# A change to a kernel

A Trainium2 kernel in raw Bass. Each change is traced through the code before it is run; then its result is given, and at the end why.

## The inputs

From the reference program:

~~~python
kernel_name = 'mk_gnn_resnorm_d2_gnn_r8_10e588'
~~~

The reference program's inputs, by name, type and shape:

~~~text
x: float32 [2500, 256]
src: int32 [82500]
dst: int32 [82500]
edge_type_8: int32 [82500]
edge_weight1: float32 [82500, 1]
L0_gnn_basis: float32 [2, 8, 256, 256]
L0_gnn_coeff: float32 [2, 8, 8]
L0_gnn_bias: float32 [2, 256]
L1_gnn_W_in: float32 [256, 256]
L1_gnn_b_in: float32 [256]
L1_gnn_W_agg: float32 [3, 256, 256]
L1_gnn_W_self: float32 [3, 256, 256]
L1_gnn_b_hid: float32 [3, 256]
L1_gnn_W_out: float32 [256, 256]
L1_gnn_b_out: float32 [256]
~~~

## The kernel

This version passes the check below. Parts that the changes do not touch are left out, as marked.

~~~python
from contextlib import ExitStack
import concourse.bass as bass
from concourse import mybir
F32 = mybir.dt.float32
BF16 = mybir.dt.bfloat16
F32R = mybir.dt.float32r
U8 = mybir.dt.uint8
F16 = mybir.dt.float16
I32 = mybir.dt.int32
ALU = mybir.AluOpType
ACT = mybir.ActivationFunctionType
AX = mybir.AxisListType.X
N = 2500
D = 256
E = 82500
R = 8
# ... lines 17 to 19 left out
NA = 215
# ... lines 21 to 24 left out
NB = 320
NS = 8 * NB
JB = 20
PB = 125
CH = 500
NC = 5
NG = 16
SP_TILES = [64 + 51 * j for j in range(12)]
ACT_SPANS = ([(16, 102)] + [(90 + 82 * j, 184 + 82 * j) for j in range(6)], [(24, 150), (138, 262), (410, 500), (488, 585)])
ACT_TILES = [tile for spans in ACT_SPANS for _, tile in spans]
ACT_FIRST = (0, len(ACT_SPANS[0]))
BY_ROWS = {l * T + tile for l in range(2) for tile in SP_TILES + [tile for _, tile in ACT_SPANS[l]]}
# ... lines 37 to 39 left out
NSS = 8
AHEAD = 6
NR = 8
# ... lines 43 to 47 left out
NP = 4
NV = 6
# ... lines 50 to 53 left out
LOW = N - 128
def edge_rows(t):
    return 128 if t < T - 1 else LASTP
def apply_plan():
    plan = ({}, {})
    for l in range(2):
        for g in range(NW):
# ... lines 61 to 63 left out
            first, by = (41, 1) if l == 0 and g == 0 else (end + 4, 2) if g < NW - 2 else (end + 3, 1)
            for k in range(10 if l == 0 else 14 if g < NW - 2 else 11):
                tile = end + 2 + (k + 1) // 2 if l == 0 and g == NW - 2 else first + by * k
# ... lines 67 to 88 left out
SP_ROWS = row_plan([(SP_TILES[j - 1] - ROW_LEAD if j else 2, tile) for j, tile in enumerate(SP_TILES)])
ACT_ROWS = [row_plan(spans) for spans in ACT_SPANS]
POOLED = [n for n in range(2 * T) if n not in BY_ROWS]
PLACE = {n: p for p, n in enumerate(POOLED)}
# ... lines 93 to 99 stand in the diff
D_SUM = {300 + 28 * c: c for c in range(NC)}
A_LOAD = {min(TW * g + 20, T - 1): g for g in range(NW)}
def unit_plan():
    plan = {}
    for gi in range(LASTG):
        first, by = (92 + 60 * gi, 6) if gi < 8 else (572, 3) if gi == 8 else (602, 2)
        for u in range(2 * NC):
            plan.setdefault(first + by * u, []).append((gi, u // 2, u % 2))
# ... lines 108 to 114 stand in the diff
def block_of(gi, c, i):
    if gi < 9:
        return 10 * gi + 2 * c + i
    return 90 + c if gi < LASTG else 95 + LAST_CV.index((c, i))
# ... lines 119 to 121 left out
UNIT_TILE = {unit_of(gi_, c_, mo_): t_ for t_, us in UNITS.items() for gi_, c_, mo_ in us}
BLOCKS_AT = {}
for t_, us in UNITS.items():
# ... lines 125 to 127 left out
def take(e, sem, v=1):
    e.wait_ge(sem, v)
    e.sem_clear(sem)
def program(nc, x, ramp, ramp_col, src_rows, srcT, dstT, etT, wT, large, small, basis, coeff, bias, W_in, b_in, W_agg, W_self,
            b_rows, W_out, b_out, out):
    def dram(name, shape, dt=F32):
        return nc.dram_tensor(name, shape, dt, kind="Internal").ap()
    H1 = dram("H1", (N + 1, D))
    X1 = dram("X1", (N, D))
# ... lines 137 to 143 stand in the diff
        def sem(name):
            return ctx.enter_context(nc.semaphore(name))
        size = {F32: 4, I32: 4, BF16: 2, F16: 2, U8: 1}
        def lay(reg, *items):
            off, got = 0, []
            for shape, dt in items:
                n = 1
                for s in shape:
                    n *= s
                nb = (n * size[dt] + 31) // 32 * 32
                assert off + nb <= reg.shape[1] * 4, (shape, off + nb)
                v = reg[:, off // 4:(off + nb) // 4]
                v = (v if dt == F32 else v.bitcast(dt))[:, 0:n]
                if len(shape) == 2:
                    v = v.rearrange("p (a b) -> p a b", b=shape[1])
                elif len(shape) == 3:
                    v = v.rearrange("p (a b c) -> p a b c", b=shape[1], c=shape[2])
                got.append(v)
                off += nb
            return got
        wts = sb("wts", [128, 8, 2, 256], F32)
        idn = sb("idn", [128, 128], F32)
        onef = sb("onef", [128, 128], F32)
        iot = sb("iot", [128, 128], F32)
        iotN = sb("iotN", [128, NB], F16)
# ... lines 169 to 186 left out
        ba2 = sb("ba2", [128, NA], F32)
        ba2i = sb("ba2i", [128, NA], I32)
# ... lines 189 to 194 left out
        degb = sb("degb", [128, N], F32)
        rdc = sb("rdc", [128, JB], F32)
        hT = sb("hT", [128, 2, N], F32)
        GS = ei[:, 0:512].bitcast(F32).rearrange("p (s f) -> p s f", f=256)
        GS8 = ei[:, 0:512].bitcast(U8).rearrange("p (s f) -> p s f", f=4 * D)
        GA = di[:, 0:512].bitcast(F32).rearrange("p (s f) -> p s f", f=256)
        GA8 = di[:, 0:512].bitcast(U8).rearrange("p (s f) -> p s f", f=4 * D)
        row_at = ei[0:len(SP_TILES) + len(ACT_TILES), 512:640]
        mask = sb("mask", [128, NW], F32)
        df, sf, aq, offf, rowf = lay(hT[:, :, :].rearrange("p k n -> p (k n)"), *[((T,), F32)] * 3, ((NA,), F32), ((NB,), F32))
        with ExitStack() as inner:
            RX = inner.enter_context(nc.sbuf_tensor("RX", [128, 13808], F32))
            RY = inner.enter_context(nc.sbuf_tensor("RY", [128, 20480], F32))
# ... lines 208 to 217 stand in the diff
        with ExitStack() as inner:
            sagg = inner.enter_context(nc.sbuf_tensor("sagg", [128, 2, N], F32))
            D8 = inner.enter_context(nc.sbuf_tensor("D8", [128, 2, N + 12], U8))
# ... lines 221 to 226 stand in the diff
        Ah = [AhG[0:PB, h, :, :] for h in range(HALVES)] + [AhS[0:PB, h, :, :] for h in range(2 * NC - HALVES)]
        Ar = sb("Ar", [128, NR, CH], F32R)
        hs = sb("hs", [128, JB, 2, 256], F32R)
        agT = sb("agT", [128, 2, 2, CH], F32)
# ... lines 231 to 233 left out
        bank = [ctx.enter_context(nc.psum_tensor(f"bank{i}", [128, 512], F32)) for i in range(8)]
        s_src0, s_src, s_dst, s_et, s_wgt, s_base, s_bas0, s_bas1, s_wts = (
            sem("s_" + n) for n in ("src0", "src", "dst", "et", "wgt", "base", "bas0", "bas1", "wts"))
        s_iota, s_prep, s_idn, s_zero, s_chk, s_red, s_flag = (
            sem("s_" + n) for n in ("iota", "prep", "idn", "zero", "chk", "red", "flag"))
        s_land = [sem(f"s_land{i}") for i in range(NG)]
        s_ix, s_at = sem("s_ix"), sem("s_at")
        s_row, s_rowA = [sem("s_row0"), sem("s_row1")], [sem("s_rowA0"), sem("s_rowA1")]
        s_sel, s_sum = sem("s_sel"), sem("s_sum")
        s_za = sem("s_za")
        s_zrow, s_fixi, s_fixh, s_fixm, s_fixc = (sem("s_" + n) for n in ("zrow", "fixi", "fixh", "fixm", "fixc"))
        s_clear, s_carry1, s_prod, s_pg = sem("s_clear"), sem("s_carry1"), sem("s_prod"), sem("s_pg")
        s_hw, s_h1w, s_h1 = sem("s_hw"), sem("s_h1w"), sem("s_h1")
        s_xw = [sem("s_xw0"), sem("s_xw1")]
        s_res, s_bn, s_std, s_rec, s_x1, s_x1d = (sem("s_" + n) for n in ("res", "bn", "std", "rec", "x1", "x1d"))
# ... lines 249 to 255 stand in the diff
        s_part, s_acc, s_half, s_own, s_ownd, s_owns, s_fin = (
            sem("s_" + n) for n in ("part", "acc", "half", "own", "ownd", "owns", "fin"))
        s_ah = [sem(f"s_ah{h}") for h in range(2 * NC)]
        s_node, s_hi, s_lo = sem("s_node"), sem("s_hi"), sem("s_lo")
        s_arP, s_arA, s_arD, s_agg, s_mean, s_relu = (sem("s_" + n) for n in ("arP", "arA", "arD", "agg", "mean", "relu"))
        s_x1b = [sem(f"s_x1b{i}") for i in range(4)]
        s_bias, s_out, s_y = sem("s_bias"), sem("s_outp"), sem("s_y")
        s_o, s_po, s_od = sem("s_o"), sem("s_po"), [sem(f"s_od{i}") for i in range(4)]
        (k_start, k_own, k_ix, k_rows, k_prod, k_z, k_x, k_tr, k_ht, k_mm, k_cp, k_row, k_st, k_back, k_y, k_bn, k_sq, k_gather, k_xd, k_md) = (
            sem("k_" + n) for n in ("start", "own", "ix", "rows", "prod", "z", "x", "tr", "ht", "mm", "cp", "row", "st", "back",
# ... lines 266 to 276 left out
        def act_setup(e):
            e.dma_start(si[:, 0:FIRST], srcT[:, 0:FIRST]).then_inc(s_src0, 16)
            e.dma_start(si[:, FIRST:T], srcT[:, FIRST:T]).then_inc(s_src, 16)
            e.dma_start(ba2i[:, :], small.to_broadcast([128, NA])).then_inc(s_base, 16)
            e.dma_start(bai[:, :], large.to_broadcast([128, NW])).then_inc(s_base, 16)
            e.dma_start(ip[:, :], ramp_col).then_inc(s_iota, 16)
            e.dma_start(rowf, ramp.to_broadcast([128, NB])).then_inc(s_iota, 16)
# ... lines 284 to 286 left out
        def rows_of(e, n, table, index):
            t, slot = n % T, PLACE[n] % NG
            k = edge_rows(t)
            e.indirect_dma_start(G[0:k, slot, :], None, table, bass.IndirectOffsetOnAxis(ap=index[0:k, t:t + 1], axis=0)).then_inc(
# ... lines 291 to 295 left out
        def dve_setup(e):
            e.memset(eps[:, :], EPS)
            e.memset(zero[:, :], 0.0).then_inc(s_zero, 1)
            e.memset(h1w[:, 0, :], 0.0).then_inc(s_zero, 1)
            e.wait_ge(s_base, 32)
            e.tensor_copy(ba[:, :], bai[:, :]).then_inc(s_prep, 1)
            e.tensor_copy(ba2[:, :], ba2i[:, :]).then_inc(s_prep, 1)
            e.wait_ge(s_prep, 2)
            e.tensor_scalar(ba[:, :], ba[:, :], float(N - 128), None, ALU.min).then_inc(s_prep, 1)
            e.tensor_scalar(pd2[:, 0:1], ba2[:, NA - 1:NA], -1.0, float(N), ALU.mult, ALU.add).then_inc(s_prep, 1)
            e.wait_ge(s_prep, 4)
            e.memset(ba[:, 0:1], 0.0).then_inc(s_prep, 1)
            e.memset(ba[:, NW - 1:NW], float(N - 128)).then_inc(s_prep, 1)
            e.memset(ba2[:, 0:1], 0.0).then_inc(s_prep, 1)
            nf = (NW - 1) * SW
            e.wait_ge(s_prep, 7)
            e.tensor_tensor(offf[:, 0:nf].rearrange("p (w t) -> p w t", t=SW), ba2[:, 0:nf].rearrange("p (w t) -> p w t", t=SW),
                            ba[:, 0:NW - 1].unsqueeze(2).to_broadcast([128, NW - 1, SW]), ALU.subtract).then_inc(s_prep, 1)
            e.tensor_scalar(offf[:, nf:NA], ba2[:, nf:NA], ba[:, NW - 1:NW], None, ALU.subtract).then_inc(s_prep, 1)
            e.tensor_tensor(pd1[:, 1:NW], ba[:, 1:NW], ba[:, 0:NW - 1], ALU.subtract).then_inc(s_prep, 1)
            e.tensor_tensor(pd2[:, 1:NA], ba2[:, 1:NA], ba2[:, 0:NA - 1], ALU.subtract).then_inc(s_prep, 1)
            e.wait_ge(s_dst, 16)
            e.tensor_copy(df, di[:, :]).then_inc(s_prep, 1)
            e.wait_ge(s_prep, 12)
            e.tensor_tensor(c1[:, :].rearrange("p (w t) -> p w t", t=TA), df.rearrange("p (w t) -> p w t", t=TA),
                            ba2[:, :].unsqueeze(2).to_broadcast([128, NA, TA]), ALU.subtract).then_inc(s_prep, 1)
            e.tensor_tensor(aq[:, 0:T - 1], df[:, 1:T], df[:, 0:T - 1], ALU.subtract).then_inc(s_prep, 1)
# ... lines 323 to 328 left out
            e.wait_ge(s_prep, 14)
            for n, (s_, _) in enumerate(low):
                e.tensor_reduce(chk[:, n:n + 1], s_, AX, ALU.min).then_inc(s_prep, 1)
            for n, (s_, _) in enumerate(high):
                e.tensor_reduce(chk[:, 5 + n:6 + n], s_, AX, ALU.max).then_inc(s_prep, 1)
            e.wait_ge(s_prep, 23)
            for n, (_, v) in enumerate(low):
                e.tensor_scalar(chk[:, n:n + 1], chk[:, n:n + 1], -1.0, float(v), ALU.mult, ALU.add).then_inc(s_prep, 1)
            for n, (_, v) in enumerate(high):
                e.tensor_scalar(chk[:, 5 + n:6 + n], chk[:, 5 + n:6 + n], float(-v), None, ALU.add).then_inc(s_prep, 1)
            e.wait_ge(s_prep, 32)
            e.tensor_reduce(chk[:, 9:10], chk[:, 0:9], AX, ALU.max).then_inc(s_chk, 1)
            e.wait_ge(s_et, 16)
            e.scalar_tensor_tensor(c2[:, :], ei[:, :], 16.0, c1[:, :], ALU.mult, ALU.add).then_inc(s_prep, 1)
            e.wait_ge(s_red, 1)
            e.tensor_reduce(chk[0:1, 10:11], bank[0][0:1, 0:128], AX, ALU.max).then_inc(s_prep, 1)
            e.wait_ge(s_prep, 34)
# ... lines 346 to 348 left out
            e.wait_ge(s_chk, 1)
            e.matmul(bank[0][0:1, 0:128], chk[:, 9:10], idn[:, :], start=True, stop=True).then_inc(s_red, 1)
        def row_base(e, ap, top):
            return e.value_load(ap, min_val=0, max_val=top)
# ... lines 353 to 359 stand in the diff
            e.wait_ge(s_prep, 40)
            e.tensor_scalar(mask[:, 0:NW - 1], pd1[:, 1:NW], 0.0, None, ALU.is_lt).then_inc(s_mask, 1)
            e.memset(mask[:, NW - 1:NW], 1.0).then_inc(s_mask, 1)
        def pool_fast(e):
# ... lines 364 to 376 left out
            e.wait_ge(s_ad, 16 * NA)
# ... lines 378 to 386 left out
        def dve_weight(e, i):
            if i < 48 or i >= 59:
                l, i_, W, r0 = (0, i, W1, WPE) if i < 48 else (1, i - 59, W2, 0)
# ... lines 390 to 401 left out
                if b == 0:
                    e.tensor_scalar(part, bas[l][:, b, :, :], c, None, ALU.mult).then_inc(s_chore, 1)
                else:
                    e.scalar_tensor_tensor(part if b < 7 else o, bas[l][:, b, :, :], c, part, ALU.mult, ALU.add).then_inc(s_chore, 1)
# ... lines 406 to 412 left out
            if i == 49:
                e.tensor_scalar(aq, sf, float(NB), None, ALU.is_ge).then_inc(s_chore, 1)
            elif i < 56:
                e.scalar_tensor_tensor(aq, sf, float(NB * (i - 48)), aq, ALU.is_ge, ALU.add).then_inc(s_chore, 1)
            elif i == 56:
                e.scalar_tensor_tensor(c1[:, :], c1[:, :], 8.0, aq, ALU.mult, ALU.add).then_inc(s_chore, 1)
            elif i == 57:
                e.scalar_tensor_tensor(bcol[:, :], aq, float(-NB), sf, ALU.mult, ALU.add).then_inc(s_chore, 1)
# ... lines 421 to 423 left out
        def dve_counts(e, a):
            for u in range(0 if a == 0 else a + 2, min(T, a + 3)):
# ... lines 426 to 429 left out
                if u % TA == 0 and u > 0:
                    w = u // TA
                    e.tensor_scalar(Mp[:, w % 4, :], iotN[:, 0:128], pd2[:, w:w + 1], None, ALU.is_equal)
                e.tensor_scalar(Mr[:, u % NSL, :], iotN[:, 0:128], c1[:, u:u + 1], None, ALU.is_equal)
                e.tensor_scalar(Nr[:, u % NSL, :], iotN[:, :], bcol[:, u:u + 1], None, ALU.is_equal).then_inc(s_hot, 1)
        def dve_ones(e):
            e.wait_ge(s_cnt, T)
            e.memset(Mr[:, 0, :], 1.0).then_inc(s_ones, 1)
        def dve_degree(e, c):
# ... lines 439 to 446 stand in the diff
            b = own_bank(u)[:, 0:CH]
            e.wait_ge(s_dmax, c + 1)
            e.wait_ge(s_own, u + 1)
            e.scalar_tensor_tensor(b, b, bT[:, 2 + mo:3 + mo], dg, ALU.add, ALU.mult).then_inc(s_ownd, 1)
# ... lines 451 to 453 left out
        def dve_low(e, g):
# ... lines 455 to 457 left out
            e.scalar_tensor_tensor(hsP[:, g % NP, 1, :], post_bank(g)[:, 0:256], mask[:, g:g + 1], hsP[:, g % NP, 0, :].bitcast(F32),
                                   ALU.mult, ALU.subtract).then_inc(s_lo0, 1)
        def dve_unit(e, gi, c, mo):
            q, o = unit_of(gi, c, mo), sagg[:, mo, c * CH:(c + 1) * CH]
            e.wait_ge(s_part, q + 1)
            if gi == 0:
                e.tensor_copy(o, unit_bank(q)[:, 0:CH]).then_inc(s_acc, 1)
            else:
                e.wait_ge(s_acc, q - 2 * NC + 1)
                if c < 4 and UNIT_TILE[q] > OWN_TILES[2 * c + mo]:
                    e.wait_ge(s_owns, 2 * c + mo + 1)
                e.tensor_tensor(o, unit_bank(q)[:, 0:CH], o, ALU.add).then_inc(s_acc, 1)
        def dve_final(e, u):
# ... lines 471 to 476 left out
            e.tensor_tensor(agT[:, c % 2, mo, :], final_bank(u)[:, 0:CH], sagg[:, mo, c * CH:(c + 1) * CH], ALU.add).then_inc(s_fin, 1)
        def dve_post(e, l, g, k):
            s, gg = g % 2, l * NW + g
            if l == 0 and k == 9:
# ... lines 481 to 485 left out
                e.tensor_tensor(hw[:, s, :], Pg[:, s, :], b1[:, :], ALU.add).then_inc(s_hw, 1)
            if l == 1 and k == 9:
# ... lines 488 to 492 left out
                e.tensor_tensor(hw[:, s, :], Pg[:, s, :], b2[:, :], ALU.add).then_inc(s_hw, 1)
                e.wait_ge(s_xw[s], 16 * (g // 2 + 1))
                e.wait_ge(s_hw, gg + 1)
                e.tensor_tensor(hw[:, s, :], hw[:, s, :], xw[:, s, :], ALU.add).then_inc(s_res, 1)
                e.wait_ge(s_res, g + 1)
                e.bn_stats(st[:, s, :], hw[:, s, :]).then_inc(s_bn, 1)
                e.wait_ge(s_bn, 2 * g + 1)
                e.bn_aggr(sm[:, s, 0:2], st[:, s, :]).then_inc(s_bn, 1)
            if l == 1 and k == 10:
                e.wait_ge(s_std, g + 1)
                e.reciprocal(sm[:, s, 3:4], sm[:, s, 2:3]).then_inc(s_rec, 1)
# ... lines 504 to 510 left out
                e.tensor_scalar(h1w[:, s, :], hw[:, s, :], sm[:, s, 0:1], sm[:, s, 3:4], ALU.subtract, ALU.mult).then_inc(s_x1, 1)
            if l == 1 and k == 13:
                dve_low(e, g)
        def dve_carry1(e, l, g):
# ... lines 515 to 517 left out
            e.tensor_scalar(Ew[:, s, :], iot[:, :], pd1[:, g:g + 1], None, ALU.is_equal).then_inc(s_carry1, 1)
        def dve_add(e, l, w):
            g, wi = divmod(w, SW)
            wg = l * NA + w
            r = row_base(e, off[0:1, w:w + 1], 127)
            o = ZA[:, g % 2, :, bass.ds(r, 16)]
# ... lines 524 to 529 left out
        def dve_select(e, v):
# ... lines 531 to 535 left out
            e.tensor_scalar(S[:, v % NSS, :], iot[:, :], c2[:, u:u + 1], wgt[:, u:u + 1], ALU.is_equal, ALU.mult).then_inc(s_sel, 1)
        def dve_fix_indices(e):
            e.wait_ge(s_chore, NCH)
            e.tensor_scalar(lowm, sf[:, 0:FIX], float(LOW), None, ALU.is_lt).then_inc(s_fixi, 1)
            e.tensor_scalar(srcB, sf[:, 0:FIX], float(-LOW), None, ALU.add).then_inc(s_fixi, 1)
            e.wait_ge(s_fixi, 1)
            e.scalar_tensor_tensor(idxf, sf[:, 0:FIX], float(-N), lowm, ALU.add, ALU.mult).then_inc(s_fixi, 1)
            e.wait_ge(s_fixi, 3)
            e.tensor_scalar(siF, idxf, float(N), None, ALU.add).then_inc(s_fixi, 1)
        def dve_layer(e, l):
            for t in range(T + (TAIL if l == 0 else 2)):
# ... lines 547 to 549 left out
                if l == 0 and t == 8:
                    e.wait_ge(s_ix, 16)
                    e.tensor_scalar(row_at, row_at, 4 * D, None, ALU.mult).then_inc(s_at, 1)
# ... lines 553 to 573 left out
                        dve_counts(e, a)
                if l == 1:
                    for gi, c, mo in UNITS.get(t - 1, []):
                        dve_unit(e, gi, c, mo)
                    if t == 264:
# ... lines 579 to 585 stand in the diff
        def act_diag(e, m_):
            if m_ == 0:
                e.wait_ge(s_idn, 1)
                e.wait_ge(s_bas0, 32)
            if m_ >= 8:
                e.wait_ge(s_w1p, m_ - 7)
            e.activation(diag[m_ % 8], idn[:, :], ACT.Copy, scale=cf[:, m_:m_ + 1]).then_inc(s_diag, 1)
        def act_weight(e, n):
# ... lines 594 to 596 left out
            if b == 7:
                e.wait_ge(s_w1p, n + 1)
                e.copy(W1[:, :, r * 256:(r + 1) * 256], bank[6 + r % 2][:, :].rearrange("p (k o) -> p k o", o=256)).then_inc(s_w1c, 1)
        def act_clear(e, l, g, k):
            gg = l * NW + g
            if gg > 1:
# ... lines 603 to 615 stand in the diff
            e.copy(Aw8[:, w % 4, :], bank[6 + w % 2][:, 0:NB]).then_inc(s_aw8, 1)
# ... lines 617 to 623 stand in the diff
            return bank[5 if q < 2 * NC * 9 else 5 + q % 2]
        def own_bank(u):
            return bank[7] if u < 2 * NC - 2 else bank[9 - u]
        def own_acc(u):
            return NU if u > 7 else sum(len(UNITS[t]) for t in UNITS if t <= OWN_TILES[u])
        def final_bank(u):
            return bank[(6, 7, 5, 2, 3, 4, 5, 2, 3, 4)[u]]
        def act_block(e, n):
# ... lines 632 to 641 left out
            e.copy(ArP[:, n % NV, :], A8[:, g % NP, c * CH:(c + 1) * CH]).then_inc(s_cv, 1)
        def act_degree(e, b):
            q = b // 5
            if b == 0:
# ... lines 646 to 653 stand in the diff
            s, gg = g % 2, l * NW + g
            if k == 7:
                if gg > 1:
                    e.wait_ge(s_hw, gg - 1)
                e.wait_ge(s_prod, gg + 1)
                e.copy(Pg[:, s, :], bank[0][:, 0:256]).then_inc(s_pg, 1)
            if l == 0 and k == 9:
# ... lines 661 to 665 left out
                e.activation(h1w[:, s, :], hw[:, s, :], ACT.Relu).then_inc(s_h1w, 1)
# ... lines 667 to 669 left out
            if l == 1 and k == 11:
# ... lines 671 to 673 left out
                e.copy(xT[:, s, :], post_bank(g)[:, 0:256]).then_inc(s_xT, 1)
            if l == 1 and k == 12:
# ... lines 676 to 678 left out
                e.activation(hwn[:, s, 0:128], post_bank(g)[:, 256:384], ACT.Identity, bias=bT[:, 0:1])
                e.activation(hwn[:, s, 128:256], post_bank(g)[:, 384:512], ACT.Identity, bias=bT[:, 1:2]).then_inc(s_hwin, 1)
                r = row_base(e, bai[0:1, g:g + 1], N - 128)
# ... lines 682 to 684 left out
                e.copy(hT[:, :, bass.ds(r, 128)], hwn[:, s, :].rearrange("p (k n) -> p k n", n=128)).then_inc(s_put, 1)
# ... lines 686 to 692 left out
        def act_fix(e, w):
# ... lines 694 to 696 left out
            e.copy(Cs[:, w % 2, :], bank[1 if w % 2 else 5][:, 0:128]).then_inc(s_fixc, 1)
        def act_layer(e, l):
            for t in range(T + (TAIL if l == 0 else 2)):
# ... lines 700 to 706 left out
                if t == 0:
                    if l == 0:
                        e.wait_ge(s_zero, 1)
                    for k in range(4):
# ... lines 711 to 717 stand in the diff
                    act_weight(e, t - LAG)
                if t < T:
                    for a in COUNTS.get(n, []):
                        act_counts(e, a)
                if l == 1:
                    for b in BLOCKS_AT.get(t, []):
                        act_block(e, b)
                    if t in EARLY_CV:
# ... lines 726 to 731 stand in the diff
            e.matmul(bank[6 + r % 2][:, :], diag[n % 8], bas0[:, b, :, :].rearrange("p k o -> p (k o)"), start=(b == 0),
                     stop=(b == 7)).then_inc(s_w1p, 1)
        def pe_counts(e, a):
            w, i = divmod(a, TA)
            b = bank[6 + w % 2]
# ... lines 737 to 743 left out
            if i == 0 and w > 0:
                e.matmul(b[:, 0:NB], Mp[:, w % 4, :], Nr[:, (a - 1) % NSL, :], start=True, stop=False)
            e.matmul(b[:, 0:NB], Mr[0:k, a % NSL, :], Nr[0:k, a % NSL, :], start=(a == 0), stop=(i == TA - 1)).then_inc(s_cnt, 1)
        def pe_apply(e, l, g, k):
            W = (W1, W2)[l]
# ... lines 749 to 758 left out
            for q in range(2 * k, 2 * k + 2):
                c, r = divmod(q, 8)
                mm = e.matmul(bank[0][:, 0:256], ZA[:, s, q, 0:128], W[:, c, r * 256:(r + 1) * 256], start=(q == 0),
                              stop=(g == 0 and q == 15))
            if k == 7:
                if g > 0:
                    e.wait_ge(s_carry1, l * (NW - 1) + g)
                    mm = e.matmul(bank[0][:, 0:256], Ew[:, s, :], Pg[:, 1 - s, :], start=False, stop=True)
                mm.then_inc(s_prod, 1)
        def pe_post(e, g, k):
            s, tb = g % 2, post_bank(g)
            if k == 11:
# ... lines 771 to 775 left out
                for c in range(2):
                    mm = e.transpose(tb[:, c * 128:(c + 1) * 128], h1w[:, s, c * 128:(c + 1) * 128], idn[:, :])
                mm.then_inc(s_x1t, 1)
            if k == 12:
                e.wait_ge(s_xT, g + 1)
                for mo in range(2):
                    for c in range(2):
                        mm = e.matmul(tb[:, 256 + 128 * mo:384 + 128 * mo], wts[:, 0, c, mo * 128:(mo + 1) * 128],
                                      xT[:, s, c * 128:(c + 1) * 128], start=(c == 0), stop=(c == 1))
                mm.then_inc(s_win, 1)
            if k == 13:
                e.wait_ge(s_hwin, g + 1)
                for c in range(2):
                    mm = e.matmul(tb[:, 0:256], hwn[:, s, c * 128:(c + 1) * 128], wts[:, 1, c, :], start=(c == 0), stop=(c == 1))
                mm.then_inc(s_node0, 1)
        def pe_unit(e, gi, c, mo):
# ... lines 792 to 794 left out
            elif q == 2 * NC * 9 + 1:
                e.wait_ge(s_dmax, NC)
# ... lines 797 to 803 left out
            for i, g in enumerate(ws):
                n = block_of(gi, c, i)
                e.wait_ge(s_cv, n + 1)
                for part in range(2):
                    mm = e.matmul(unit_bank(q)[:, 0:CH], hsP[:, g % NP, part, mo * 128:(mo + 1) * 128], ArP[:, n % NV, :],
                                  start=(i + part == 0), stop=(i == len(ws) - 1 and part == 1))
            mm.then_inc(s_part, 1)
        def pe_own(e, u):
            c, mo = divmod(u, 2)
            e.wait_ge(s_put, PUT[c])
            if u == 0:
                e.wait_ge(s_rdc, 1)
            elif u < 8:
                e.wait_ge(s_owns, u)
            else:
                e.wait_ge(s_lo0, NW - 9 + u)
            for k in range(2):
# ... lines 821 to 830 stand in the diff
            g, n = GROUPS[LASTG][i], block_of(LASTG, c, i)
            if u == 0:
                e.wait_ge(s_lo0, g + 1)
            if u == 0 and i == 0:
# ... lines 835 to 839 left out
            for part in range(2):
                mm = e.matmul(final_bank(u)[:, 0:CH], hsP[:, g % NP, part, mo * 128:(mo + 1) * 128], ArP[:, n % NV, :],
                              start=(i + part == 0), stop=False)
            mm.then_inc(s_half, 1)
        def pe_final(e, u):
# ... lines 845 to 849 left out
            for i in range(0 if u >= HALVES else 2, 3):
                g, n = GROUPS[LASTG][i], block_of(LASTG, c, i)
                e.wait_ge(s_cv, n + 1)
                for part in range(2):
                    mm = e.matmul(final_bank(u)[:, 0:CH], hsP[:, g % NP, part, mo * 128:(mo + 1) * 128], ArP[:, n % NV, :],
                                  start=(i + part == 0), stop=(i + part == 3))
            mm.then_inc(s_part, 1)
        def pe_degree(e, b):
            c, j = divmod(b, JB)
            if b == 0:
                e.wait_ge(s_ones, 1)
                e.wait_ge(s_aw8, NA)
            if j == 0 and c > 1:
                e.wait_ge(s_dmax, c - 1)
            e.wait_ge(s_dcv, b + 1)
            e.matmul(bank[6 + c % 2][:, 0:CH], Mr[0:PB, 0, :], Dr[0:PB, b % 5, :], start=(j == 0), stop=(j == JB - 1)).then_inc(s_dpe, 1)
        def pe_sums_of(e, l, t):
            wg = l * NA + t // TA
            if t % TA < TA - 1:
                return
            if wg > 2:
# ... lines 871 to 878 left out
            for c in range(2):
                if ahead:
                    e.matmul(bank[2 + wg % 3][:, c * 128:(c + 1) * 128], h1w[:, (NW - 1) % 2, c * 128:(c + 1) * 128], Cs[:, w % 2, :],
                             start=True, stop=False)
                for i in range(TA):
                    n, k = l * T + t - TA + 1 + i, edge_rows(t - TA + 1 + i)
                    if n in PLACE:
                        rows = G[0:k, PLACE[n] % NG, c * 128:(c + 1) * 128]
                        if c == 0:
                            e.wait_ge(s_land[PLACE[n] % NG], 16 * (PLACE[n] // NG + 1))
                    elif n - l * T in SP_TILES:
                        q = l * len(SP_TILES) + SP_TILES.index(n - l * T)
                        rows = GS[:, q % 2, c * 128:(c + 1) * 128]
                        if c == 0:
                            e.wait_ge(s_row[q % 2], 16 * 128 * (q // 2 + 1))
                    else:
                        q = ACT_TILES.index(n - l * T, ACT_FIRST[l])
                        rows = GA[:, q % 2, c * 128:(c + 1) * 128]
                        if c == 0:
                            e.wait_ge(s_rowA[q % 2], 16 * 128 * (q // 2 + 1))
                    mm = e.matmul(bank[2 + wg % 3][:, c * 128:(c + 1) * 128], rows,
                                  S[0:k, n % NSS, :], start=(i == 0 and not ahead), stop=(i == TA - 1))
                    if c == 1:
                        mm.then_inc(s_sum, 1)
        def pe_fix(e, w):
# ... lines 904 to 909 left out
            for i in range(TA):
                u = TA * w + i
                mm = e.matmul(bank[1 if w % 2 else 5][:, 0:128], P[:, u, :], S[:, (T + u) % NSS, :], start=(i == 0),
                              stop=(i == TA - 1))
            mm.then_inc(s_fixm, 1)
        def pe_layer(e, l):
            for t in range(T + (TAIL if l == 0 else 2)):
# ... lines 917 to 934 left out
                if l == 1:
                    for gi, c, mo in UNITS.get(t, []):
                        pe_unit(e, gi, c, mo)
                    if t == T - 3:
                        pe_half(e, 0, 0)
                    if t == T - 2:
                        pe_half(e, 0, 1)
# ... lines 942 to 949 stand in the diff
            r = row_base(e, bai[0:1, g:g + 1], N - 128)
            if g > 0:
                e.wait_ge(s_stored, 16 * g)
            e.dma_start(dst[bass.ds(r, 128), :], src_).then_inc(s_stored, 16)
        def sp_load_x(e, g):
            r = row_base(e, bai[0:1, g:g + 1], N - 128)
# ... lines 956 to 959 left out
            e.dma_start(xw[:, g % 2, :], x[bass.ds(r, 128), :]).then_inc(s_xw[g % 2], 16)
        def sp_zero_rows(e):
            e.wait_ge(s_zero, 2)
            e.dma_start(H1[LOW:N, :], h1w[:, 0, :]).then_inc(s_zrow, 16)
            e.dma_start(H1[N:N + 1, :], h1w[0:1, 0, :]).then_inc(s_zrow, 16)
# ... lines 965 to 967 left out
        def bytes_of(table):
            return table.bitcast(U8).rearrange("(o n) f -> o (n f)", o=1)
        def row_addresses(row, r, engine):
            _, values = nc.values_load_multi_w_load_instructions(
                ei[row:row + 1, 512 + r:512 + r + ROW_AT], engines=[engine], min_val=0, max_val=(N - 1) * 4 * D,
                skip_runtime_bounds_check_because="indices are numbers of rows of the table")
            return values
        sp_at, act_at = [], []
        def sp_rows(e, l, t):
            table, many = bytes_of(x if l == 0 else H1), len(SP_TILES)
            for j, r in SP_ROWS.get(t, []):
# ... lines 979 to 985 left out
                if r % ROW_AT == 0:
                    sp_at[:] = row_addresses(j, r, mybir.EngineType.SP)
                e.dma_start(GS8[r:r + 1, q % 2, :], table[0:1, bass.ds(sp_at[r % ROW_AT], 4 * D)]).then_inc(s_row[q % 2], 16)
        def act_rows(e, l, t):
            table = bytes_of(x if l == 0 else H1)
            for j, r in ACT_ROWS[l].get(t, []):
                q = ACT_FIRST[l] + j
                if q + r == 0:
                    e.wait_ge(s_at, 1)
                if l == 1 and j + r == 0:
                    e.wait_ge(s_h1, 16 * NW)
                if r == 0 and q > 1:
                    e.wait_ge(s_sum, (T if q - 2 >= ACT_FIRST[1] else 0) + ACT_TILES[q - 2] + 1)
                if r % ROW_AT == 0:
                    act_at[:] = row_addresses(len(SP_TILES) + q, r, mybir.EngineType.Activation)
                e.dma_start(GA8[r:r + 1, q % 2, :], table[0:1, bass.ds(act_at[r % ROW_AT], 4 * D)]).then_inc(s_rowA[q % 2], 16)
        def sp_layer(e, l):
# ... lines 1003 to 1005 left out
            for t in range(T + (TAIL if l == 0 else 2)):
                n = l * T + t
                sp_rows(e, l, t)
                for g, k in STEPS[l].get(t, []):
                    if l == 0 and k == 9:
                        e.wait_ge(s_h1w, g + 1)
                        sp_store(e, H1, g, h1w[:, g % 2, :], s_h1)
                    if l == 1 and k == 10:
                        sp_post(e, g)
                if l == 1:
                    if t in A_LOAD:
                        sp_load_rows(e, A_LOAD[t])
                    if t in D_LOAD:
                        sp_load_degrees(e, D_LOAD[t])
                    if t == 600:
                        e.wait_ge(s_dcv, NC * JB)
                        sp_load_half(e, 0)
        def sp_load_rows(e, g):
            r = row_base(e, bai[0:1, g:g + 1], N - 128)
# ... lines 1025 to 1029 left out
                gp = last_group(g - NP)
                e.wait_ge(s_cv, block_of(gp, NC - 1, len(GROUPS[gp]) - 1) + 1)
            e.wait_ge(s_ad, 16 * min(NA, SW * (g + 1)))
            e.dma_start(A8[:, g % NP, 0:N], Ad[bass.ds(r, 128), 0:N]).then_inc(s_a8[g % NP], 16)
        def sp_load_degrees(e, q):
# ... lines 1035 to 1044 stand in the diff
                s_ah[h], 16)
        def sp_post(e, g):
            e.wait_ge(s_x1, g + 1)
            sp_store(e, X1, g, h1w[:, g % 2, :], s_x1d)
            if g + 2 < NW:
# ... lines 1050 to 1058 left out
        def convert(e, n, on_act):
# ... lines 1060 to 1068 left out
            if on_act:
                e.copy(o, i_).then_inc(s_arA, 1)
# ... lines 1071 to 1081 left out
        def pe_node(e, l, j):
# ... lines 1083 to 1088 left out
            for k in range(2):
                mm = e.matmul(b[0:PB, 0:256], hT[:, k, j * PB:(j + 1) * PB], wts[:, 1 + 2 * l, k, :], start=(k == 0), stop=(k == 1))
            mm.then_inc(s_node, 1)
        def act_node(e, l, j):
            if l > 1:
                e.wait_ge(s_agg, ((l - 1) * NC - 1) * JB + j + 1)
            elif j == 0:
                e.wait_ge(s_prod, 2 * NW)
                e.wait_ge(s_rdc, 1)
            e.wait_ge(s_node, (l - 1) * JB + j + 1)
            e.activation(hs[0:PB, j, 0, :], bank[6 + j % 2][0:PB, 0:256], ACT.Copy, scale=rdc[0:PB, j:j + 1]).then_inc(s_hi, 1)
        def dve_node(e, l, j):
            e.wait_ge(s_hi, (l - 1) * JB + j + 1)
            e.scalar_tensor_tensor(hs[0:PB, j, 1, :], bank[6 + j % 2][0:PB, 0:256], rdc[0:PB, j:j + 1], hs[0:PB, j, 0, :].bitcast(F32),
                                   ALU.mult, ALU.subtract).then_inc(s_lo, 1)
        def pe_aggregate(e, l, c, j):
            i = (l - 1) * NC + c
# ... lines 1106 to 1118 left out
            for mo in range(2):
                for q in range(2):
                    mm = e.matmul(bank[bs[mo]][:, 0:CH], hs[0:PB, j, q, mo * 128:(mo + 1) * 128], Ar[0:PB, n % NR, :],
                                  start=(j == 0 and q == 0), stop=(j == JB - 1 and q == 1))
            mm.then_inc(s_agg, 1)
        def pe_self(e, l, c):
            i = (l - 1) * NC + c
            e.wait_ge(s_relu, 2 * (i + 1))
            for mo in range(2):
                for k in range(2):
                    e.matmul(bank[2 * (i % 2) + mo][:, 0:CH], wts[:, 2 + 2 * l, k, mo * 128:(mo + 1) * 128],
                             hT[:, k, c * CH:(c + 1) * CH], start=False, stop=False)
        def dve_mean(e, l, c):
# ... lines 1132 to 1135 left out
            for mo in range(2):
                e.scalar_tensor_tensor(agT[:, s, mo, :], degb[:, c * CH:(c + 1) * CH], bT[:, 2 + 2 * l + mo:3 + 2 * l + mo],
                                       bank[2 * s + mo][:, 0:CH], ALU.mult, ALU.add).then_inc(s_mean, 1)
        def dve_last_mean(e):
            e.wait_ge(s_relu, 2 * (3 * NC - 2))
            e.wait_ge(s_agg, 2 * NC * JB)
            for half in range(2):
                a, b = half * 2 * PB, half * 2 * PB + 2 * PB
                for mo in range(2):
                    e.scalar_tensor_tensor(agT[:, 1, mo, a:b], degb[:, N - CH + a:N - CH + b], bT[:, 6 + mo:7 + mo],
                                           bank[2 + mo][:, a:b], ALU.mult, ALU.add).then_inc(s_mean, 1)
        def act_last_combine(e):
            for half in range(2):
                a, b = half * 2 * PB, half * 2 * PB + 2 * PB
                for mo in range(2):
                    e.wait_ge(s_mean, 2 * (2 * NC - 1) + 2 * half + mo + 1)
                    e.activation(hT[:, mo, N - CH + a:N - CH + b], agT[:, 1, mo, a:b], ACT.Relu).then_inc(s_relu, 1)
        def act_combine(e, l, c):
            i = (l - 1) * NC + c
            for mo in range(2):
                e.wait_ge(s_mean, 2 * i + mo + 1)
                e.activation(hT[:, mo, c * CH:(c + 1) * CH], agT[:, i % 2, mo, :], ACT.Relu).then_inc(s_relu, 1)
# ... lines 1158 to 1171 left out
        def pe_output(e, j):
# ... lines 1173 to 1179 left out
            for k in range(2):
                mm = e.matmul(out_bank(j)[0:PB, 0:256], hT[:, k, j * PB:(j + 1) * PB], wts[:, 7, k, :], start=(k == 0), stop=(k == 1))
            mm.then_inc(s_out, 1)
        def dve_output(e, j):
# ... lines 1184 to 1191 left out
            e.scalar_tensor_tensor(y, out_bank(j)[0:PB, 0:256], rdc[0:PB, j:j + 1], x1b[0:PB, s, :], ALU.mult, ALU.add).then_inc(s_y, 1)
# ... lines 1193 to 1200 left out
        def dve_output_end(e, j):
            s = j % 4
            e.wait_ge(s_std, NW + j + 1)
            e.reciprocal(sm[0:PB, s, 3:4], sm[0:PB, s, 2:3]).then_inc(s_rec, 1)
# ... lines 1205 to 1209 left out
            e.tensor_scalar(ob[0:PB, s, :], yb[0:PB, s, :], sm[0:PB, s, 0:1], sm[0:PB, s, 3:4], ALU.subtract,
                            ALU.mult).then_inc(s_o, 1)
        def pool_norm(e, j):
# ... lines 1213 to 1215 left out
            e.tensor_scalar(ob[0:PB, s, :], yb[0:PB, s, :], sm[0:PB, s, 0:1], sm[0:PB, s, 3:4], ALU.subtract,
                            ALU.mult).then_inc(s_po, 1)
# ... lines 1218 to 1229 left out
        def act_relu(e, u):
            c, mo = divmod(u, 2)
            e.wait_ge(s_fin, u + 1)
            e.activation(hT[:, mo, c * CH:(c + 1) * CH], agT[:, c % 2, mo, :], ACT.Relu).then_inc(s_relu, 1)
        def pe_mean_layers(e):
# ... lines 1235 to 1259 left out
            for l in (1, 2):
                for c in range(NC):
                    for j in range(JB):
# ... lines 1263 to 1266 left out
                        begun, _ = out_at(l, c, j)
# ... lines 1268 to 1272 left out
        def act_mean_layers(e):
# ... lines 1274 to 1302 left out
            for l in (1, 2):
                for c in range(NC):
                    for j in range(JB):
# ... lines 1306 to 1311 left out
                        begun, _ = out_at(l, c, j)
# ... lines 1313 to 1382 left out
        (vW2, vG, vS, acc, vy, vz, vh, vh2, wone, brow, dw, vone, ix, base, vrow, vdf, vsf, vt, idx) = lay(
            RY, ((2, 2048), F32), ((256,), F32), ((128,), F32), ((257,), F32), ((256,), F32), ((256,), F32),
            ((2, 128), F32), ((2, 128), F32), ((T,), F32), ((4 * D,), F32), ((2,), F32), ((1,), F32), ((1,), I32),
            ((1,), F32), ((2048,), F32), ((T,), F32), ((T,), F32), ((T,), F32), ((T,), I32))
        brow4 = brow.rearrange("p (l c) -> p l c", c=D)
        T1g = T1.rearrange("n (r o) -> (n r) o", o=D)
        T2g = T2.rearrange("n (r o) -> (n r) o", o=D)
        def block(ap, k):
            return ap[bass.ds(k * PB, PB), :]
# ... lines 1392 to 1395 left out
        def dve_sums(e, index, key, weight):
            settle(e, e.memset(acc, 0.0))
            with e.Fori(0, T) as t:
                settle(e, e.tensor_copy(ix, index[:, bass.ds(t, 1)]))
                settle(e, e.tensor_copy(dw[:, 0:1], key[:, bass.ds(t, 1)]))
# ... lines 1401 to 1418 left out
        def pe_turned(e, src_):
            for k in range(2):
                mm = e.transpose(bank[2][:, k * 128:k * 128 + PB], src_[0:PB, k * 128:(k + 1) * 128], idn[0:PB, 0:PB])
# ... lines 1422 to 1425 left out
        def pe_product(e, pairs, cols, done):
            last = 2 * len(pairs) - 1
            for i, (h_, w_) in enumerate(pairs):
                for k in range(2):
                    mm = e.matmul(bank[3][0:PB, 0:cols], h_[:, k, 0:PB], w_[:, k, :], start=(i + k == 0), stop=(2 * i + k == last))
# ... lines 1431 to 1610 left out
        def _(e):
# ... lines 1612 to 1619 left out
        def _(e):
# ... lines 1621 to 1628 left out
        def _(e):
# ... lines 1630 to 1638 left out
        def _(e):
# ... lines 1640 to 1645 left out
        def _(e):
# ... lines 1647 to 1698 left out
~~~

## The check

Each version is built for the chip and then run in the instruction-level simulator with its race detector on. The run must end, and the outputs must be finite and agree with the reference within bounds. A version can fail by a data race, a semaphore race, a deadlock, NaN or inf, wrong values, a read of memory that it has not written, or a refusal by the build. The simulator fills memory that was never written with NaN and refuses most reads of bytes that still belong to an earlier tile. The race detector takes semaphore waits and drains, with what follows from them, as order. Queue order serves between TensorE's matmuls and transposes, except in the row-tile case below; on another engine it does not order a compute instruction's write after an earlier compute instruction's read, whatever the distance. It also counts as data races, when nothing orders them, two engines on one PSUM bank and 32-partition quadrant, reads included; two matmuls from different row tiles of one tiling mode into one bank and quadrant; and two Pool instructions in which different Q7 cores both read or both write the same 16 partitions, the cores being counted from each operand's start partition. A wait on an engine's compute instruction covers its earlier compute instructions. Most reads of SBUF or PSUM bytes last written under another tensor's name are refused, padding included.

## Change 1, to the kernel above

~~~diff
--- before.py
+++ after.py
@@ -93,7 +93,7 @@
 POOL_NORM = (16, 17, 18)
 NU = 2 * NC * LASTG
 HALVES = 6
-D_LOAD = {262 + 7 * q: q for q in range(JB)}
+D_LOAD = {257 + 7 * q: q for q in range(JB)}
 D_BLOCK = {}
 for b_ in range(NC * JB):
     D_BLOCK.setdefault(270 + 7 * b_ // 5, []).append(b_)
@@ -108,7 +108,9 @@
     return plan
 UNITS = unit_plan()
 PUT = [7, 11, 15, 19, NW]
-OWN_TILES = (420, 424, 428, 432, 490, 494, 623, 628)
+OWN_TILES = (424, 436, 448, 460, 490, 502, 623, 628)
+COLUMNS = {tile + 6: c for tile, c in D_SUM.items()}
+AD_AT = 5
 OWN = {tile: u for u, tile in enumerate(OWN_TILES)}
 LAST_CV = [(c, i) for i in range(3) for c in range(3)] + [(c, i) for c in (3, 4) for i in range(3)]
 EARLY_CV = {634 + i: 95 + i for i in range(6)}
@@ -137,7 +139,7 @@
     Ad = dram("Ad", (N + 16, NS), U8)
     T1, T2 = dram("T1", (N, R * D)), dram("T2", (N, R * D))
     H = [dram(f"H{i}_", (N, D)) for i in range(4)]
-    Adw = Ad.rearrange("d (a b) -> (d a) b", b=NB)
+    Adb = Ad.rearrange("(o n) f -> o (n f)", o=1)
     with ExitStack() as ctx:
         def sb(n, s, d):
             return ctx.enter_context(nc.sbuf_tensor(n, s, d))
@@ -208,10 +210,10 @@
         bas0, bas1, W1 = lay(RX, ((8, 2, 256), F32), ((8, 2, 256), F32), ((2, 2048), F32))
         bas = [bas0, bas1]
         P, Cs, lowm, srcB, idxf, siF = lay(RX, ((FIX, 128), F32), ((2, 128), F32), *[((FIX,), F32)] * 3, ((FIX,), I32))
-        (Mr, Nr, Aw8, Mp, G, S, W2, ZA, Ew, Pg, hw, h1w, xw, xT, hwn) = lay(
+        (Mr, Nr, Aw8, Mp, G, S, W2, ZA, Ew, Pg, hw, h1w, xw, xT, hwn, D8c) = lay(
             RY, ((NSL, 128), BF16), ((NSL, NB), BF16), ((4, NB), U8), ((4, 128), BF16), ((NG, 256), F32),
             ((NSS, 128), F32), ((2, 2048), F32), ((2, 16 * ZC), F32), ((2, 128), F32), ((2, 256), F32),
-            ((2, 256), F32), ((2, 256), F32), ((2, 256), F32), ((2, 256), F32), ((2, 256), F32))
+            ((2, 256), F32), ((2, 256), F32), ((2, 256), F32), ((2, 256), F32), ((2, 256), F32), ((N + 12,), U8))
         ZA = ZA.rearrange("p s (q c) -> p s q c", c=ZC)
         Dr = Nr.rearrange("p a b -> p (a b)")[:, 0:5 * CH].rearrange("p (s n) -> p s n", n=CH)
         diag = [v[:, k, h * 128:(h + 1) * 128] for v in (xw, xT) for k in range(2) for h in range(2)]
@@ -221,6 +223,7 @@
             A8 = inner.enter_context(nc.sbuf_tensor("A8", [128, NP, N + 4], U8))
             ArP = inner.enter_context(nc.sbuf_tensor("ArP", [128, NV, CH], F32R))
             hsP = inner.enter_context(nc.sbuf_tensor("hsP", [128, NP, 2, 256], F32R))
+        Dg = [D8[:, 0, :], D8[:, 1, :], D8c]
         AhS = sb("AhS", [128, NC * 2 - HALVES, JB // 2, CH], U8)
         AhG = sb("AhG", [128, HALVES, JB // 2, CH], U8)
         sb("pad", [128, 1308], F32)
@@ -249,7 +252,7 @@
         s_x1t, s_xT, s_win, s_put = (sem("s_" + n) for n in ("x1t", "xT", "win", "put"))
         s_chore, s_diag, s_w1p, s_w1c = (sem("s_" + n) for n in ("chore", "diag", "w1p", "w1c"))
         s_hot, s_cnt, s_aw8, s_ad = (sem("s_" + n) for n in ("hot", "cnt", "aw8", "ad"))
-        s_d8 = [sem("s_d8_0"), sem("s_d8_1")]
+        s_d8 = [sem(f"s_d8_{i}") for i in range(3)]
         s_ones, s_dcv, s_dpe, s_dmax, s_dcol, s_rdc = (sem("s_" + n) for n in ("ones", "dcv", "dpe", "dmax", "dcol", "rdc"))
         s_a8 = [sem(f"s_a8_{i}") for i in range(NP)]
         s_mask, s_cv, s_hwin, s_node0, s_hi0, s_lo0 = (sem("s_" + n) for n in ("mask", "cv", "hwin", "node0", "hi0", "lo0"))
@@ -353,7 +356,7 @@
         def dve_bases(e):
             e.tensor_copy(bai[:, :], ba[:, :]).then_inc(s_prep, 1)
             e.tensor_copy(off[:, :], offf).then_inc(s_prep, 1)
-            e.tensor_scalar(ba2i[:, :], ba2[:, :], 8.0, None, ALU.mult).then_inc(s_prep, 1)
+            e.tensor_scalar(ba2i[:, :], ba2[:, :], float(NS), None, ALU.mult).then_inc(s_prep, 1)
             e.tensor_scalar(pd1[:, 1:NW], pd1[:, 1:NW], -1.0, ip[:, 0:1], ALU.mult, ALU.add).then_inc(s_prep, 1)
             e.tensor_scalar(pd2[:, 1:NA], pd2[:, 1:NA], -8.0, None, ALU.mult).then_inc(s_prep, 1)
             e.memset(onef[:, :], 1.0).then_inc(s_prep, 1)
@@ -439,8 +442,8 @@
             e.wait_ge(s_dpe, JB * (c + 1))
             e.tensor_scalar(degb[:, c * CH:(c + 1) * CH], bank[6 + c % 2][:, 0:CH], 1.0, None, ALU.max).then_inc(s_dmax, 1)
         def dve_columns(e):
-            e.wait_ge(s_dcol, 1)
-            e.reciprocal(rdc[0:PB, :], bank[7][0:PB, 0:JB]).then_inc(s_rdc, 1)
+            e.wait_ge(s_dcol, NC)
+            e.reciprocal(rdc[0:PB, :], bank[2][0:PB, D:D + JB]).then_inc(s_rdc, 1)
         def dve_own(e, u):
             c, mo = divmod(u, 2)
             dg, o = degb[:, c * CH:(c + 1) * CH], sagg[:, mo, c * CH:(c + 1) * CH]
@@ -579,7 +582,7 @@
                         dve_ones(e)
                     if t in D_SUM:
                         dve_degree(e, D_SUM[t])
-                    if t == 417:
+                    if t == 420:
                         dve_columns(e)
                     if t - 1 in OWN:
                         dve_own(e, OWN[t - 1])
@@ -603,13 +606,17 @@
                 e.wait_ge(s_prod, gg - 1)
             o = ZA[:, g % 2, 4 * k:4 * k + 4, :].rearrange("p q c -> p (q c)")
             e.copy(o, zero[:, 0:1].to_broadcast([128, 4 * ZC])).then_inc(s_clear, 1)
+        count_at = []
         def act_counts(e, a):
             w, i = divmod(a, TA)
             if i < TA - 1:
                 return
             if w == 0:
                 e.wait_ge(s_prep, 40)
-            r = row_base(e, ba2i[0:1, w:w + 1], 8 * (N - 1))
+            if w % AD_AT == 0:
+                _, count_at[:] = nc.values_load_multi_w_load_instructions(
+                    ba2i[0:1, w:w + AD_AT], engines=[mybir.EngineType.Activation], min_val=0, max_val=(N - 1) * NS,
+                    skip_runtime_bounds_check_because="bases are numbers of rows of the table")
             if w >= 4:
                 e.wait_ge(s_ad, 16 * (w - 3))
             e.wait_ge(s_cnt, a + 1)
@@ -617,7 +624,8 @@
             if w > 0:
                 e.wait_ge(s_ad, 16 * w)
             e.wait_ge(s_aw8, w + 1)
-            e.dma_start(Adw[bass.ds(r, 128), :], Aw8[:, w % 4, :]).then_inc(s_ad, 16)
+            e.dma_start(Adb[0:1, bass.ds(count_at[w % AD_AT], 128 * NB)].rearrange("o (p f) -> (o p) f", f=NB),
+                        Aw8[:, w % 4, :]).then_inc(s_ad, 16)
         def last_group(g):
             return [i for i, ws in enumerate(GROUPS) if g in ws][0]
         def unit_bank(q):
@@ -646,8 +654,8 @@
                 e.wait_ge(s_cnt, T)
             if b >= 5:
                 e.wait_ge(s_dpe, b - 4)
-            e.wait_ge(s_d8[q % 2], 16 * (q // 2 + 1))
-            e.copy(Dr[0:PB, b % 5, :], D8[0:PB, q % 2, b % 5 * CH:(b % 5 + 1) * CH]).then_inc(s_dcv, 1)
+            e.wait_ge(s_d8[q % 3], 16 * (q // 3 + 1))
+            e.copy(Dr[0:PB, b % 5, :], Dg[q % 3][0:PB, b % 5 * CH:(b % 5 + 1) * CH]).then_inc(s_dcv, 1)
         def post_bank(g):
             return bank[1 if g < NW - 1 else 0]
         def act_post(e, l, g, k):
@@ -711,7 +719,6 @@
                         act_clear(e, l, 0, k)
                 if t % TW in (24, 25, 26, 27) and t // TW + 1 < NW and t < T:
                     act_clear(e, l, t // TW + 1, t % TW - 24)
-                act_rows(e, l, t)
                 for g, k in STEPS[l].get(t, []):
                     act_post(e, l, g, k)
                 if l == 0 and LAG <= t < 8 * WPE + LAG:
@@ -726,6 +733,7 @@
                         act_block(e, EARLY_CV[t])
                     for b in D_BLOCK.get(t + 2, []):
                         act_degree(e, b)
+                act_rows(e, l, t)
         def pe_weight(e, n):
             r, b = divmod(n, 8)
             e.wait_ge(s_diag, n + 1)
@@ -821,10 +829,10 @@
                 mm = e.matmul(own_bank(u)[:, 0:CH], wts[:, 2, k, mo * 128:(mo + 1) * 128], hT[:, k, c * CH:(c + 1) * CH],
                               start=(k == 0), stop=(k == 1))
             mm.then_inc(s_own, 1)
-        def pe_columns(e):
-            e.wait_ge(s_dmax, NC)
-            for j in range(JB):
-                mm = e.matmul(bank[7][0:PB, j:j + 1], degb[0:1, j * PB:(j + 1) * PB], onef[0:1, 0:1], start=True, stop=True)
+        def pe_columns(e, c):
+            e.wait_ge(s_dmax, c + 1)
+            for j in range(4 * c, 4 * c + 4):
+                mm = e.matmul(bank[2][0:PB, D + j:D + j + 1], degb[0:1, j * PB:(j + 1) * PB], onef[0:1, 0:1], start=True, stop=True)
             mm.then_inc(s_dcol, 1)
         def pe_half(e, i, u):
             c, mo = divmod(u, 2)
@@ -942,8 +950,8 @@
                         pe_half(e, 0, 2)
                     for b in D_BLOCK.get(t, []):
                         pe_degree(e, b)
-                    if t == 416:
-                        pe_columns(e)
+                    if t in COLUMNS:
+                        pe_columns(e, COLUMNS[t])
                     if t in OWN:
                         pe_own(e, OWN[t])
         def sp_store(e, dst, g, src_, s_stored):
@@ -1035,10 +1043,10 @@
             c, first = q // 4, q % 4 * 5
             if q == 0:
                 e.wait_ge(s_ad, 16 * NA)
-            if q > 1:
-                e.wait_ge(s_dcv, 5 * (q - 1))
-            e.dma_start(D8[0:PB, q % 2, 0:N].rearrange("p (j n) -> p j n", n=CH),
-                        Ad[first * PB:(first + 5) * PB, c * CH:(c + 1) * CH].rearrange("(j p) n -> p j n", p=PB)).then_inc(s_d8[q % 2], 16)
+            if q > 2:
+                e.wait_ge(s_dcv, 5 * (q - 2))
+            e.dma_start(Dg[q % 3][0:PB, 0:N].rearrange("p (j n) -> p j n", n=CH),
+                        Ad[first * PB:(first + 5) * PB, c * CH:(c + 1) * CH].rearrange("(j p) n -> p j n", p=PB)).then_inc(s_d8[q % 3], 16)
         def sp_load_half(e, h):
             c, first = h // 2, h % 2 * (JB // 2)
             e.dma_start(Ah[h], Ad[first * PB:(first + JB // 2) * PB, c * CH:(c + 1) * CH].rearrange("(j p) n -> p j n", p=PB)).then_inc(
~~~

### Trace

1. The diff in order.
   - `D_LOAD` starts at tile 257, not 262.
   - `OWN_TILES` moves u=0..3 and u=5. `COLUMNS` (from `D_SUM`) and `AD_AT` are new.
   - `Adw` becomes the flat view `Adb`.
   - `D8c` joins `RY`, `Dg` lists three slots, and `s_d8` has three semaphores.
   - `ba2i` is scaled by `NS`.
   - `dve_columns` waits `s_dcol` for NC and reads bank 2, columns 256 to 275. It moves from t 417 to 420.
   - `act_counts` loads five bases at once and stores through `Adb`.
   - `act_degree` and `sp_load_degrees` go modulo 3.
   - `act_rows` moves to the end of ACT's step.
   - `pe_columns` is split in five and writes bank 2 instead of bank 7.

2. Space in `RY`: 20480 × 4 = 81920 bytes. Aw8 1280, Mp 1024, G 16384, S 4096, W2 16384, Ew 1024 and the six two-slot tiles 12288 give 52480. `D8c` is 2512 bytes padded to 2528, which makes 55008. ZA takes 128·ZC, and ZC's line is left out; 144 would give 18432, total 73440. Mr and Nr take 896·NSL, and Dr needs NSL·320 ≥ 2500, so NSL ≥ 8: 7168, total 80608. That fits for these values, though the two constants are unseen. The second region still overlays RX only (20000+5024+10016+12000+8192 = 55232 = 13808·4), so `D8c` lies clear of it.

3. Does the three-slot ring reuse a slot too early? Load q waits `s_dcv >= 5 * (q - 2)`. The slot's last readers are blocks of load q-3, the last numbered 5(q-3)+4, which brings the count to 5(q-2). For q=3 that is 5, after blocks 0..4. For q=19, slot 1, it is 85, after load 16. The reader waits `16 * (q // 3 + 1)`: q=0 needs 16, q=10 needs 64, q=19 needs 112 = 7·16 for loads 1,4,7,10,13,16,19. Two loads never share a semaphore in flight, because the later one waits for the earlier one's readers. `D8c` is written and read as RY bytes, columns 0:2500 on 125 partitions. This closes.

4. Is the flat address right? Before: row 8·ba2 of 320 bytes = 2560·ba2. Now: NS·ba2 = 2560·ba2. The largest start is 2499·2560 = 6397440, plus 128·320 = 40960, giving 6438400, below 2516·2560 = 6440960. The values are exact in fp32. Loads happen at w=0,5,...,210; 210+5 = 215 = NA, so the slice stays inside `ba2i`. The load at w=0 stands after `s_prep >= 40`. Destination and source are both 128 × 320 bytes. Addressing closes.

5. Can the moved `act_rows` or the earlier `D_LOAD` hang? Row DMAs still wait only on `s_at`, `s_h1` and `s_sum`, and they now stand later in the same step. The first degree load waits `s_ad >= 16 * NA`. The counts schedule is left out, but `dve_ones` at t=264 already waits for `s_cnt` T, and SP's tile-268 rows are needed only later. No cycle appears in the printed lines.

6. Bank 2 in layer 1. `pe_sums_of` writes `bank[2 + wg % 3]`, columns 0:256, with wg = 215 + t//3 when t % 3 = 2. Bank 2 therefore belongs to w = 1 mod 3, finished at t = 5 mod 9 if the call has no lag. `COLUMNS` tiles are 306, 334, 362, 390, 418, residues 0, 1, 2, 3, 4 mod 9. Each lies between two sums in bank 2. The sums group is issued whole within one call, so the column matmuls' `start=True` clears no open group. Later sums clear bits only, never columns 256:276, so the values survive.

7. Does the final read collide with PE? `dve_columns` at DVE step 420 waits five `s_dcol`, the last from tile 418. PE writes bank 2 again at tile 419 (w=139, wg=354). The read is safe if DVE's add of wg 354, which consumes that sum, stands earlier in its stream; the placement of `dve_add` is left out. The next write, at 428, follows `pe_own` u=0 at 424, which waits `s_rdc >= 1`. That side closes.

8. Does `pe_columns` write bank 2 while DVE reads the preceding sum there? At tile 306 the last bank-2 sum is w=100, wg=315, finished at 302. DVE's `dve_add` of it cannot begin before PE's tile 302. `pe_columns` waits only `s_dmax >= 1`, an instruction of DVE step 300, so a wait on it covers only DVE work before wg 315's add. The old version wrote bank 7, which no sums use.

9. Other waits PE passes between 302 and 306. The sum at 305 is wg 316, bank 3; three-bank reuse needs only the add of wg 313 (the wait's line is left out, `if wg > 2`). Its S tiles reach 305; with `AHEAD = 6` and `NSS = 8`, select 305 would belong to DVE step 300, though its call is unseen. The group-3 unit at 302 needs DVE's unit of 296, done in step 297; the next unit is at 308. `pe_apply` for window 9 needs adds through w=99. `s_dcv` comes from ACT, whose printed waits there name PE and DMA. No printed chain reaches wg 315's add.

10. Disjoint columns do not help. The Trainium skill's page on PSUM says a TensorE write and a VectorE read of the same bank and 32-partition quadrant collide even at disjoint columns. Both touch partitions 0..124. At 362 the same question arises: the preceding bank-2 sum is wg 333, and the sum at 362 (wg 335) needs only wg 332's add. At 334 the apply of window 10 may cover w=109.

11. Weighing: ring and addresses close, space and the final read as far as they can be formed. The open access is `pe_columns` into bank 2 beside `dve_add`, first at tile 306. The forecast is a PSUM bank race reported by the detector, with reserve because the select and add schedules are left out and a wait there could order the two.

Verdict before the run: it fails with a data race (chance of passing: 45 in 100).

### Result

The version failed with a data race.

~~~text
PsumBankConflict: PSUM bank conflict (core 0): PE WRITE(bank2) and the earlier DVE READ(bank2) both use PSUM bank 2, partitions 0-31, and nothing orders them: the earlier instruction is DVE instruction #3121 and engine PE is only synchronized with DVE instructions through #3115.
Prior Instruction I-29489 : DVE TensorTensor out=[dt.float32@RY_set:R[DVE_tmp_29494][[20480, 128], [144, 16], [1, 16]]] in=[dt.float32@RY_set:R[DVE_tmp_29494][[20480, 128], [144, 16], [1, 16]], dt.float32@bank2_set:[[512, 128], [1, 256]]] op=AluOpType.add  update:S[s_za]++1
Current Instruction I-6391 :  PE Matmult wait:S[s_dmax]>=1 out=[dt.float32@bank2_set+256:[[512, 125], [1, 1]]] in=[dt.float32@onef_set:[[128, 1], [1, 1]], dt.float32@degb_set:[[2500, 1], [1, 125]]] start_tensor_calc=True stop_tensor_calc=True tile_size=(32, 128) tile_position=(0, 0) 
~~~

## Trying a fix

Step 8 found this: the matmul into bank 2 waits only `s_dmax` >= 1, and PE is synchronized with DVE only through #3115, while the add that increments `s_za` is #3121. `pe_columns` needs that add's count. Step 7's final read rests on a left-out line, so it gets a wait on tile 419's sum.

~~~diff
--- before.py
+++ after.py
@@ -444,4 +444,5 @@
         def dve_columns(e):
             e.wait_ge(s_dcol, NC)
+            e.wait_ge(s_sum, T + 420)
             e.reciprocal(rdc[0:PB, :], bank[2][0:PB, D:D + JB]).then_inc(s_rdc, 1)
         def dve_own(e, u):
@@ -832,4 +833,5 @@
         def pe_columns(e, c):
             e.wait_ge(s_dmax, c + 1)
+            e.wait_ge(s_za, NA + 9 * c + 101)
             for j in range(4 * c, 4 * c + 4):
                 mm = e.matmul(bank[2][0:PB, D + j:D + j + 1], degb[0:1, j * PB:(j + 1) * PB], onef[0:1, 0:1], start=True, stop=True)
~~~

The last bank 2 sums before the five column tiles are w = 100, 109, 118, 127 and 136, so `NA + 9 * c + 101` covers each add if `s_za` gains one per window. `s_sum` >= T + 420 puts the final read after tile 419's write, and `s_rdc` holds back the next one. The risks are a left-out detail of the `s_za` count, a wait cycle from the placement of the adds, and a hidden second fault. Passing is likely. Chance of passing: 80 in 100.

The patched version passed the check.

The run confirms that waits on `s_za` and `s_sum` remove the reported conflict, on the simulator and not on a chip. The count `NA + 9 * c + 101` was inferred from left-out lines, and the pass supports it. The patch cures the fault and keeps bank 2. It gives up some freedom of PE to run ahead of DVE's adds. The `s_sum` wait was not tested alone: it may only repeat an order that DVE already has.

## Why change 1 failed

The rule is in the message and in the Trainium skill's page on PSUM: two engines on one bank and quadrant need an order, whichever columns they touch. Before the change the column matmuls wrote `bank[7]`, which no window sum uses, so `s_dmax` sufficed. A chip has the same unordered pair: an overlap would raise `PSUM_COLLISION` and spoil reads. Whether timing makes them overlap is not run.

The trace in hindsight. The forecast was right. Step 8 decided it, and step 9's conclusion that no PE wait reaches the add holds as well. That the add is the one of wg 315 (w=100 of layer 1) is not printed in the message.

Steps 2, 5, 6, 7, 9 and 10 rested on left-out lines: the sizes of ZC and NSL, the counts schedule, a sums call without lag, the place of `dve_add`, the select schedule and the reuse wait. The build accepted the space, which settles step 2. Steps 7 and 10, on the final read and the later columns, stay open for the failing version. The patched version still uses bank 2 and puts a wait at both places, so its pass does not tell whether the failing version needed them.

To carry over. When a small PE result is moved into spare columns of a PSUM bank in use, check that PE's waits cover the last access, read or write, by another engine to that bank and quadrant, not only to those columns. Check also that the read of the result is ordered against PE's later writes there.
